# A change to a kernel

A Trainium2 kernel in Tile for eight cores. Each change is traced through the code before it is run; then its result is given, and at the end why.

## The inputs

From the reference program:

~~~python
kernel_name = 'mk_cond_resid_d2_seqx_r2_f672d7'
_drawn_inputs = setup_float32
def setup_float32(seed: int=0):
    np.random.seed(seed)
    _w = jnp.asarray
    def _rec_inputs():
        import jax
        import jax.numpy as jnp
        _rk = jax.random.key(0)
        x = -0.000125 + 0.9999 * jax.random.normal(jax.random.fold_in(_rk, 1), (16, 512, 512), jnp.float32)
        _lenS = 512 - jax.random.randint(jax.random.fold_in(_rk, 7), (16,), 0, max(1, 512 // 4) + 1, jnp.int32)
        _lenS2 = 512 - jax.random.randint(jax.random.fold_in(_rk, 8), (16,), 0, max(1, 512 // 4) + 1, jnp.int32)
        cond_1024 = -0.00493535 + 1.00056 * jax.random.normal(jax.random.fold_in(_rk, 11), (16, 512), jnp.float32)
        return (x, cond_1024)
    x, cond_1024 = _rec_inputs()
    def _L0_cond_setup():
        import jax, jax.numpy as jnp
        import numpy as np
        import math
        N, T, D, H = (64, 256, 512, 512)
        key = jax.random.key(0)
        k1, k2, k3, k4 = jax.random.split(key, 4)
        x = jax.random.normal(k1, (N, T, D), dtype=jnp.float32)
        h0 = jax.random.normal(k2, (N, H), dtype=jnp.float32)
        Wx = jax.random.normal(k3, (D, 4 * H), dtype=jnp.float32) / math.sqrt(D)
        Wh = jax.random.normal(k4, (H, 4 * H), dtype=jnp.float32) / math.sqrt(H)
        b = jnp.zeros((4 * H,), dtype=jnp.float32)
        return {'x': x, 'h0': h0, 'Wx': Wx, 'Wh': Wh, 'b': b}
    _L0_cond_all = _L0_cond_setup()
    _L0_cond_in = {k: v for k, v in _L0_cond_all.items() if k in ('Wx', 'Wh', 'b')}
    del _L0_cond_all
    def _L1_cond_setup():
        import jax, jax.numpy as jnp
        import numpy as np
        N, T, D, H = (128, 256, 512, 512)
        key = jax.random.key(0)
        k1, k2, k3, k4 = jax.random.split(key, 4)
        x = jax.random.normal(k1, (N, T, D), dtype=jnp.float32)
        h0 = jax.random.normal(k2, (N, H), dtype=jnp.float32)
        Wx = jax.random.normal(k3, (D, H), dtype=jnp.float32) / np.sqrt(D)
        Wh = jax.random.normal(k4, (H, H), dtype=jnp.float32) / np.sqrt(H)
        b = jnp.zeros((H,), dtype=jnp.float32)
        return {'x': x, 'h0': h0, 'Wx': Wx, 'Wh': Wh, 'b': b}
    _L1_cond_all = _L1_cond_setup()
    _L1_cond_in = {k: v for k, v in _L1_cond_all.items() if k in ('Wx', 'Wh', 'b')}
    del _L1_cond_all
    return {'x': x, 'cond_1024': cond_1024, 'L0_cond_Wx': _L0_cond_in['Wx'], 'L0_cond_Wh': _L0_cond_in['Wh'], 'L0_cond_b': _L0_cond_in['b'], 'L1_cond_Wx': _L1_cond_in['Wx'], 'L1_cond_Wh': _L1_cond_in['Wh'], 'L1_cond_b': _L1_cond_in['b']}
def setup_float32(seed=0):
    import zlib
    import numpy as np
    out = dict(_drawn_inputs(seed))
    spreads = {'L0_cond_b': (0.0, 0.1), 'L1_cond_b': (0.0, 0.1)}
    factors = {}
    for name, (base, spread) in spreads.items():
        noise = np.random.default_rng([zlib.crc32(name.encode()), seed]).standard_normal(out[name].shape)
        drawn = base * np.exp(spread * noise) if base else spread * noise
        out[name] = jnp.asarray(drawn.astype(out[name].dtype))
    for name, factor in factors.items():
        out[name] = (out[name] * factor).astype(out[name].dtype)
    return out
def setup_inputs():
    return {k: jnp.asarray(v).astype(jnp.bfloat16) for k, v in setup_float32(0).items()}
~~~

## The kernel

This version passes the check below.

~~~python
import concourse.bass as bass
import concourse.tile as tile
from concourse import mybir
from concourse.kernels.custom_comms.operand import get_peer_info
from concourse.libnrt import ArmIdentity
from concourse.masks import make_identity
AF = mybir.ActivationFunctionType
ALU = mybir.AluOpType
BF = mybir.dt.bfloat16
F32 = mybir.dt.float32
NB = 4
T = 512
XB = 32
NXB = T // XB
GROUPS = [32] * 14 + [16] * 3 + [8, 4, 4]
START = [sum(GROUPS[:i]) for i in range(len(GROUPS))]
NG = len(GROUPS)
PIECES = [(n,) for n in GROUPS[:-1]] + [(2, 1, 1)]
TAIL = sum(n <= 8 for n in GROUPS)
PB = [(0, 8), (8, 32)] + [(i * XB, (i + 1) * XB) for i in range(1, NXB)]
NPB = len(PB)
XCHUNKS = [(1, 4), (4, 8), (8, 12), (12, 16)]
ORDER = [
    ("g", 0, 0, 0), ("g", 0, 2, 0), ("f", 0, 0, 0), ("B", 0, 2, 0), ("g", 0, 1, 0), ("f", 0, 2, 0), ("B", 0, 1, 0),
    ("f", 0, 1, 0), ("f", 2, 0, 0), ("g", 2, 0, 0), ("f", 2, 1, 0), ("g", 2, 1, 0), ("g", 2, 2, 0), ("g", 1, 0, 0),
    ("B", 0, 3, 0), ("f", 2, 2, 0), ("f", 1, 2, 0), ("f", 1, 0, 0), ("f", 3, 0, 0), ("f", 3, 2, 0), ("g", 3, 0, 0),
    ("f", 2, 3, 0), ("f", 1, 3, 0), ("g", 3, 2, 0), ("f", 3, 1, 0), ("g", 1, 2, 0), ("f", 1, 1, 0), ("f", 3, 3, 0),
    ("g", 3, 1, 0), ("f", 0, 3, 0), ("g", 1, 1, 0), ("o", 2, 0, 0), ("o", 1, 0, 0), ("o", 3, 0, 0), ("o", 0, 0, 0),
    ("g", 2, 3, 0), ("g", 0, 3, 0), ("o", 2, 2, 0), ("g", 3, 3, 0), ("g", 1, 3, 0), ("o", 1, 2, 0), ("o", 0, 2, 0),
    ("o", 3, 2, 0), ("A", 0, 2, 1), ("o", 2, 3, 0), ("A", 0, 1, 1), ("o", 2, 1, 0), ("o", 1, 1, 0), ("A", 0, 0, 1),
    ("o", 0, 1, 0), ("o", 3, 1, 0), ("o", 3, 3, 0), ("o", 0, 3, 0), ("o", 1, 3, 0), ("A", 0, 3, 1), ("B", 0, 0, 1),
]
ACT_ORDER = [
    ("Ao", 3, -1), ("T", 3, -1), ("Af", 0, 0), ("Af", 2, 0), ("Ag", 0, 0), ("Ag", 2, 0), ("Af", 1, 0),
    ("Af", 3, 0), ("Ag", 1, 0), ("Ao", 0, 0), ("T", 0, 0), ("T", 2, 0), ("Ag", 3, 0), ("Ao", 2, 0),
    ("T", 1, 0), ("Ao", 1, 0),
]
DVE_ORDER = [
    ("H", 1, -1), ("H", 3, -1), ("M", 0, 0), ("M", 2, 0), ("S", 0, 0), ("S", 2, 0), ("M", 1, 0),
    ("M", 3, 0), ("S", 1, 0), ("H", 0, 0), ("S", 3, 0), ("H", 2, 0),
]
SLOT = {"g": 0, "i": 1, "f": 2, "o": 3}
RG = 4
COL = {"i": 0, "f": 512, "o": 1024, "g": 1536}
ARMS = 128
def input_shard_spec():
    return {
        "x": (("core_b", "hbm"), None, None),
        "cond_1024": (("core_b", "hbm"), None),
    }
class Streams:
    def __init__(self, tc, tag, engines):
        self.engines = engines
        self.sem = {e: tc.alloc_semaphore(f"{tag}_{e}") for e in engines}
        self.sems = list(self.sem.values())
        self.total = {}
        self.by = {}
        self.pos = {}
        self.ops = {e: [] for e in engines}
    def add(self, e, key, waits, fn, signal=True, sem=None, n=None):
        op = {"waits": waits, "fn": fn, "sem": None, "know": None}
        if signal:
            s = sem or self.sem[e]
            self.total[s] = self.total.get(s, 0) + 1
            self.by.setdefault(s, []).append(op)
            self.pos[key] = (s, n or self.total[s])
            op["sem"] = s
            op["n"] = n or self.total[s]
        self.ops[e].append(op)
    def reduce(self):
        at = {e: 0 for e in self.engines}
        know = {e: {} for e in self.engines}
        fired = {}
        makers = {}
        for s, ops in self.by.items():
            for op in ops:
                makers.setdefault((s, op["n"]), []).append(op)
        moved = True
        while moved:
            moved = False
            for e in self.engines:
                while at[e] < len(self.ops[e]):
                    op = self.ops[e][at[e]]
                    need = {}
                    for key in op["waits"]:
                        s, n = key[1:] if key[0] == "ext" else self.pos.get(key, (None, 0))
                        if n > 0:
                            need[s] = max(n, need.get(s, 0))
                    if any(s in self.total and fired.get(s, 0) < n for s, n in need.items()):
                        break
                    k = know[e]
                    new = {s: n for s, n in need.items() if n > k.get(s, 0)}
                    told = {}
                    for s, n in new.items():
                        for m in makers.get((s, n), []):
                            for s2, n2 in m["know"].items():
                                if s2 != s:
                                    told[s2] = max(n2, told.get(s2, 0))
                    op["need"] = [(s, n) for s, n in new.items() if told.get(s, 0) < n]
                    for s, n in list(new.items()) + list(told.items()):
                        k[s] = max(n, k.get(s, 0))
                    op["know"] = dict(k)
                    if op["sem"] is not None:
                        fired[op["sem"]] = fired.get(op["sem"], 0) + 1
                    at[e] += 1
                    moved = True
        assert all(at[e] == len(self.ops[e]) for e in self.engines), "the static orders deadlock"
    def emit(self, e):
        eng = self.engines[e]
        rank = {self.sem[o]: i for i, o in enumerate(("act", "pe", "dve"))}
        rank[self.sem[e]] = -1
        for op in self.ops[e]:
            items = sorted(op["need"], key=lambda it: rank.get(it[0], -2))
            for sem, n in items[:-1]:
                eng.wait_ge(sem, n)
            ins = op["fn"]()
            if items:
                ins.wait_op(items[-1][0], items[-1][1], "sem-ge")
            if op["sem"] is not None:
                ins.then_inc(op["sem"], 1)
def kernel(tc, ins, outs):
    nc = tc.nc
    pe, act, dve, pool, sp = nc.tensor, nc.scalar, nc.vector, nc.gpsimd, nc.sync
    out = outs[0]
    pid = nc.partition_id()
    with tc.sbuf_pool(name="sb", bufs=1) as sb, tc.psum_pool(name="ps", bufs=1) as ps, \
            tc.tile_pool(name="dram", bufs=1, space=bass.MemoryType.DRAM) as dr:
        Wh0 = sb.tile([128, 4, 2048], BF, name="Wh0")
        Wx0 = sb.tile([128, 4, 2048], BF, name="Wx0")
        Wh1 = sb.tile([128, 4, 512], BF, name="Wh1")
        Wx1 = sb.tile([128, 4, 512], BF, name="Wx1")
        ident = sb.tile([128, 128], BF, name="ident")
        ones = sb.tile([128, 128], BF, name="ones")
        b1m = sb.tile([128, 512], BF, name="b1m")
        b0r = sb.tile([16, 128], BF, name="b0r")
        c0r = sb.tile([NB, 512], BF, name="c0r")
        c0T = sb.tile([128, 4, NB], BF, name="c0T")
        xs0 = sb.tile([128, 512], BF, name="xs0")
        xs = sb.tile([128, NXB, 512], BF, name="xs")
        xT = sb.tile([128, NXB, 4, NB, XB], BF, name="xT")
        xW = sb.tile([128, T, 4, 16], BF, name="xW")
        Ht = sb.tile([128, T * 16], BF, name="Ht")
        x1 = [sb.tile([128, 32, 16], BF, name=f"x1_{i}") for i in range(2)]
        h1 = [sb.tile([128, 32, 16], BF, name=f"h1_{i}") for i in range(2)]
        y = [sb.tile([128, 4, NB, 32], BF, name=f"y_{i}") for i in range(2)]
        x1t = [sb.tile([128, 16, n], BF, name=f"x1t{i}") for i, n in enumerate(GROUPS[-TAIL:])]
        h1t = [sb.tile([128, 16, n], BF, name=f"h1t{i}") for i, n in enumerate(GROUPS[-TAIL:])]
        yt = [sb.tile([(4 if g < NG - TAIL else 16) * n, 512], BF, name=f"yt{g}") for g, n in enumerate(GROUPS)]
        gath = [dr.tile([3, 4 * n, 512], BF, name=f"gath{g}") for g, n in enumerate(GROUPS[:NG - TAIL])]
        GI = [[sb.tile([128, 24], F32, name=f"GI{j}{p}") for p in range(2)] for j in range(4)]
        FO = [[sb.tile([128, 2 * NB], F32, name=f"FO{j}{p}") for p in range(2)] for j in range(4)]
        Ct = [[sb.tile([128, 12], F32, name=f"C{j}{p}") for p in range(2)] for j in range(4)]
        Tt = [[sb.tile([128, NB], F32, name=f"T{j}{p}") for p in range(2)] for j in range(4)]
        zero = sb.tile([128, 512], BF, name="zero")
        B = [ps.tile([128, 512], F32, name=f"B{i}") for i in range(8)]
        act.dma_start(out=xs0[:], in_=ins["x"][:, 0:XB, :])
        act.dma_start(out=b0r[:], in_=ins["L0_cond_b"][:].rearrange("(m p) -> m p", p=128))
        act.dma_start(out=c0r[:], in_=ins["cond_1024"][:, :])
        make_identity(nc, ident[:])
        for j in range(4):
            for p in range(2):
                dve.memset(Ct[j][p][:], 0.0)
                dve.memset(GI[j][p][:], 0.0)
                dve.memset(GI[j][p][:].rearrange("p (d b three) -> p d b three", d=2, three=3)[:, 0, :, 1], 1.0)
                dve.memset(GI[j][p][:].rearrange("p (d b three) -> p d b three", d=2, three=3)[:, 1, :, 0], 1.0)
        pool.memset(ones[:], 1.0)
        pool.memset(b1m[:], 0.0)
        pool.memset(zero[:], 0.0)
        for k in range(4):
            pe.matmul(B[4][:, k * 128:(k + 1) * 128], xs0[:, k * 128:(k + 1) * 128], ident[:], start=True, stop=True)
        dve.tensor_copy(xT[:, 0].rearrange("p k b t -> p (k b t)"), B[4][:])
        dve.tensor_scalar_mul(b0r[0:4, :], b0r[0:4, :], 0.5)
        for k in range(4):
            pe.matmul(B[5][:, k * NB:(k + 1) * NB], c0r[:, k * 128:(k + 1) * 128], ident[0:NB, 0:NB], start=True, stop=True)
        dve.tensor_copy(c0T[:], B[5][:, 0:16].rearrange("p (k b) -> p k b", k=4))
        l0 = Streams(tc, "l0", {"pe": pe, "act": act, "dve": dve})
        both = [tc.alloc_semaphore(f"both{j}") for j in range(4)]
        l1 = Streams(tc, "l1", {"pe": pe, "act": act, "dve": dve})
        fin = tc.alloc_semaphore("fin")
        outsem = tc.alloc_semaphore("outsem")
        sent = tc.alloc_semaphore("sent")
        zsem = tc.alloc_semaphore("zsem")
        xsem = [tc.alloc_semaphore(f"xsem{i}") for i in range(len(XCHUNKS))]
        wsem = tc.alloc_semaphore("wsem")
        wxsem = [tc.alloc_semaphore(f"wxsem{i}") for i in range(4)]
        whsem = {g: tc.alloc_semaphore(f"whsem_{g}") for g in "ifog"}
        xwsem = [tc.alloc_semaphore(f"xwsem{i}") for i in range(NPB)]
        hsem = [[tc.alloc_semaphore(f"hsem{g}_{i}") for i in range(len(PIECES[g]))] for g in range(NG)]
        gsem = [tc.alloc_semaphore(f"gsem{g}") for g in range(NG)]
        at = {}
        for k in range(ARMS):
            arm = ArmIdentity(k, n=ARMS)
            at[arm.logical] = arm.pa
        PAIR, GATHER = 8, 16
        def hid(t, k):
            if t < 0:
                return c0T[:, k, :]
            return Ht[:, t * 16 + k * NB:t * 16 + (k + 1) * NB]
        def group(m, t):
            lo = t - (t - m * RG // 8) % RG
            return max(lo, 0), min(lo + RG, T)
        left = {}
        def l0_pe(ty, k, j, t):
            m = j if ty in "gA" else 4 + j
            lo, hi = group(m, t)
            bank = B[m]
            if ty in "AB":
                if t == lo:
                    free = ("Ag", j, t - 1) if ty == "A" else ("Ao", j, t - 1)
                    s0 = 0 if ty == "A" else 2 * NB
                    arrived = [("ext", xwsem[blk], PAIR) for blk, (b0, b1) in enumerate(PB) if b0 < hi and b1 > lo]
                    l0.add("pe", ("A", m, t), [free] + arrived, lambda: pe.matmul(
                        bank[:, 0:(hi - lo) * 2 * NB], ident[:], xW[:, lo:hi, j, s0:s0 + 2 * NB], start=True, stop=False, skip_group_check=True), signal=False)
                return
            free = {"g": ("Ag", j, t - 1), "f": ("Ao", j, t - 1), "o": ("Af", j, t)}[ty]
            left[(ty, j, t)] = left.get((ty, j, t), 0) + 1
            last = left[(ty, j, t)] == 4
            gates = {"g": "gi", "f": "f", "o": "o"}[ty]
            for n, g in enumerate(gates):
                c = COL[g] + j * 128
                d = ((t - lo) * 2 + SLOT[g] % 2) * NB
                fin_mm = last and n == len(gates) - 1
                end = fin_mm and t == hi - 1 and ty != "f"
                loaded = ("scale", k) if g == "i" else ("ext", whsem[g], 16)
                l0.add("pe", ("P" + ty, j, t), [("H", k, t - 1), free, loaded], lambda d=d, c=c, end=end: pe.matmul(
                    bank[:, d:d + NB], Wh0[:, k, c:c + 128], hid(t - 1, k), start=False, stop=end, skip_group_check=True), signal=fin_mm)
        def l0_ew(kind, j, t):
            p, q = t % 2, (t + 1) % 2
            gi = GI[j][p][:]
            by3 = gi.rearrange("p (d b three) -> p d b three", d=2, three=3)
            C3 = Ct[j][p][:].rearrange("p (b three) -> p b three", three=3)[:, :, 2]
            Cp = Ct[j][q][:].rearrange("p (b three) -> p b three", three=3)[:, :, 2]
            F, O, TT = FO[j][p][:, 0:NB], FO[j][p][:, NB:2 * NB], Tt[j][p]
            dg = (t - group(j, t)[0]) * 2 * NB
            df = (t - group(4 + j, t)[0]) * 2 * NB
            if kind == "Ag":
                dst = bass.AP(gi.tensor, gi.offset + 2, [gi.ap[0], [11, 2], [3, NB]])
                l0.add("act", (kind, j, t), [("Pg", j, t)], lambda: act.activation(
                    dst, B[j][:, dg:dg + 2 * NB].rearrange("p (d b) -> p d b", d=2), AF.Tanh), sem=both[j], n=2 * t + 2)
            elif kind == "Af":
                l0.add("act", (kind, j, t), [("Pf", j, t)], lambda: act.activation(F, B[4 + j][:, df:df + NB], AF.Sigmoid))
            elif kind == "Ao":
                l0.add("act", (kind, j, t), [("Po", j, t)], lambda: act.activation(O, B[4 + j][:, df + NB:df + 2 * NB], AF.Sigmoid))
            elif kind == "T":
                l0.add("act", (kind, j, t), [("S", j, t)], lambda: act.activation(TT[:], C3, AF.Tanh, scale=0.5))
            elif kind == "M":
                l0.add("dve", (kind, j, t), [("Af", j, t)], lambda: dve.tensor_tensor(by3[:, 1, :, 2], F, Cp, ALU.mult), sem=both[j], n=2 * t + 2)
            elif kind == "S":
                l0.add("dve", (kind, j, t), [("M", j, t), ("Ag", j, t)], lambda: dve.tensor_tensor_scan(
                    Ct[j][p][:], gi[:, 0:12], gi[:, 12:24], 0.0, ALU.mult, ALU.add))
            elif kind == "H":
                l0.add("dve", (kind, j, t), [("T", j, t), ("Ao", j, t)], lambda: dve.tensor_tensor(hid(t, j), O, TT[:], ALU.mult))
        for k in range(4):
            l0.add("dve", ("scale", k), [("ext", whsem["i"], 16)], lambda k=k: dve.tensor_scalar_mul(
                Wh0[:, k, 0:512], Wh0[:, k, 0:512], 0.5))
        for n in range(-2, T + 2):
            for ty, k, j, off in ORDER:
                if 0 <= n + off < T:
                    l0_pe(ty, k, j, n + off)
            for kind, j, off in ACT_ORDER + DVE_ORDER:
                if 0 <= n + off < T:
                    l0_ew(kind, j, n + off)
        for k in range(4):
            l1.add("dve", ("scale", k), [("ext", wxsem[k], 16)], lambda k=k: dve.tensor_scalar_mul(
                Wx0[:, k, 0:512], Wx0[:, k, 0:512], 0.5))
        def project(blk, j, k, gates):
            lo, hi = PB[blk]
            n = NB * (hi - lo)
            for g in gates:
                loaded = ("scale", k) if g == "i" else ("ext", wxsem[k], 16)
                c, d = COL[g] + j * 128, SLOT[g] * n
                last_mm = k == 3 and g == gates[-1]
                l1.add("pe", ("pp", blk, j), [loaded, ("tc", lo // XB)], lambda c=c, d=d, last_mm=last_mm: pe.matmul(
                    B[j][:, d:d + n], Wx0[:, k, c:c + 128], xT[:, lo // XB, k, :, lo % XB:lo % XB + hi - lo],
                    start=False, stop=last_mm, skip_group_check=True), signal=last_mm)
        def begin(blk, j):
            n = NB * (PB[blk][1] - PB[blk][0])
            sel = ident[0:16, 0:16].rearrange("p (g j) -> p j g", g=4)[:, j]
            for d, gates, m in ((0, 1, 3), (n, 1, 0), (2 * n, 2, 1)):
                l1.add("pe", None, [("ev", blk - 1, j)], lambda d=d, gates=gates, m=m: pe.matmul(
                    B[j][:, d:d + gates * n], b0r[:], sel[:, m:m + gates].unsqueeze(2).to_broadcast([16, gates, n]),
                    start=(d == 0), stop=False, skip_group_check=True), signal=False)
        def evacuate(blk, j):
            lo, hi = PB[blk]
            dst = xW[:, lo:hi, j, :].rearrange("p t c -> p c t")
            src = B[j][:, 0:16 * (hi - lo)].rearrange("p (c t) -> p c t", c=16)
            e, fn = ("act", act.copy) if j % 2 == 0 else ("dve", dve.tensor_copy)
            l1.add(e, ("ev", blk, j), [("pp", blk, j)], lambda: fn(dst, src))
        for blk, (lo, hi) in enumerate(PB):
            xb = lo // XB
            if xb > 0:
                ch = next(i for i, (c0, c1) in enumerate(XCHUNKS) if c0 <= xb < c1)
                bank = B[4 + xb % 2]
                for k in range(4):
                    l1.add("pe", ("tp", xb), [("ext", xsem[ch], 64), ("tc", xb - 2)], lambda bank=bank, k=k, xb=xb: pe.matmul(
                        bank[:, k * 128:(k + 1) * 128], xs[:, xb, k * 128:(k + 1) * 128], ident[:], start=True, stop=True), signal=(k == 3))
                l1.add("dve", ("tc", xb), [("tp", xb)], lambda bank=bank, xb=xb: dve.tensor_copy(
                    xT[:, xb].rearrange("p k b t -> p (k b t)"), bank[:]))
            if blk == 0:
                for j in range(4):
                    begin(blk, j)
                for k in range(4):
                    for j in range(4):
                        project(blk, j, k, "gfoi")
            else:
                for j in range(4):
                    begin(blk, j)
                    for k in range(4):
                        project(blk, j, k, "gfoi")
            for j in range(4):
                evacuate(blk, j)
        R = [B[0], B[1]]
        Y = [B[2], B[3]]
        free_banks = [("ext", wsem, 48), ("ev", NPB - 1, 2), ("ev", NPB - 1, 3)]
        def bias(bank, G, waits):
            for j in range(4):
                l1.add("pe", None, waits, lambda j=j: pe.matmul(
                    bank[:, 0:G * 16].rearrange("p (t c) -> p t c", c=16)[:, :, j * NB:(j + 1) * NB], b1m[:, j * 128:(j + 1) * 128],
                    ones[:, 0:G * NB].rearrange("p (t b) -> p t b", b=NB), start=(j == 0), stop=False, skip_group_check=True), signal=False)
        def inputs(bank, lo, n, src, waits, key):
            for j in range(4):
                for k in range(4):
                    l1.add("pe", key, waits, lambda j=j, k=k: pe.matmul(
                        bank[:, lo * 16:(lo + n) * 16].rearrange("p (t c) -> p t c", c=16)[:, :, j * NB:(j + 1) * NB],
                        Wx1[:, k, j * 128:(j + 1) * 128], src(k), start=False, stop=False, skip_group_check=True),
                        signal=(j == 3 and k == 3))
        def add_x(key, dst, t0, G, waits):
            blk, tb = divmod(t0, XB)
            l1.add("dve", key, waits, lambda: dve.tensor_tensor(
                dst.rearrange("p t (k b) -> p t k b", k=4),
                Ht[:, t0 * 16:(t0 + G) * 16].rearrange("p (t k b) -> p t k b", k=4, b=NB),
                xT[:, blk, :, :, tb:tb + G].rearrange("p k b t -> p t k b"), ALU.add))
        def step(t, bank, c, dst, waits):
            for j in range(4):
                for k in range(4):
                    l1.add("pe", ("r", t), [("h", t - 1)], lambda j=j, k=k: pe.matmul(
                        bank[:, c * 16 + j * NB:c * 16 + (j + 1) * NB], Wh1[:, k, j * 128:(j + 1) * 128],
                        state[t - 1][:, k * NB:(k + 1) * NB], start=False, stop=(j == 3 and k == 3), skip_group_check=True),
                        signal=(j == 3 and k == 3))
            l1.add("act", ("h", t), [("r", t)] + waits, lambda: act.activation(dst, bank[:, c * 16:(c + 1) * 16], AF.Tanh))
            state[t] = dst
        def finish_long(g):
            G, yg, Yb = GROUPS[g], y[g % 2], Y[g % 2]
            xg, hc = x1[g % 2][:, 0:G, :], h1[g % 2][:, 0:G, :]
            l1.add("dve", ("y", g), [("h", START[g] + G - 1), ("tr", g - 2)], lambda: dve.tensor_tensor(
                yg[:].rearrange("p k b t -> p k (b t)")[:, :, 0:NB * G].rearrange("p k (b t) -> p t k b", b=NB),
                xg.rearrange("p t (k b) -> p t k b", k=4),
                hc.rearrange("p t (k b) -> p t k b", k=4), ALU.add))
            for k in range(4):
                l1.add("pe", ("tr", g), [("y", g), ("cp", g - 2)], lambda k=k: pe.matmul(
                    Yb[0:NB * G, k * 128:(k + 1) * 128], yg[:, k].rearrange("p b t -> p (b t)")[:, 0:NB * G], ident[:],
                    start=True, stop=True, skip_group_check=True), signal=(k == 3))
            l1.add("dve", ("cp", g), [("tr", g)], lambda: dve.tensor_copy(yt[g][:], Yb[0:NB * G, :]))
        def finish_short(g):
            G = GROUPS[g]
            for buf, keys, done_ in ((x1t[g - NG], [("x1", g), ("cp", g - 2)], False), (h1t[g - NG], [("h", START[g] + G - 1)], True)):
                for k in range(4):
                    bk = (Y[g % 2], B[4 + g % 2])[k // 2]
                    l1.add("pe", (("tr_lo", g), ("tr", g))[k // 2], keys, lambda k=k, bk=bk, buf=buf, done_=done_: pe.matmul(
                        bk[0:NB * G, k % 2 * 128:(k % 2 + 1) * 128], buf[:, k * NB:(k + 1) * NB, :].rearrange("p b t -> p (b t)"), ident[:],
                        start=(not done_ and k % 2 == 0), stop=done_, skip_group_check=True), signal=(done_ and k % 2 == 1))
            l1.add("dve", ("cp_lo", g), [("tr_lo", g)], lambda: dve.tensor_copy(yt[g][0:NB * G, 0:256], Y[g % 2][0:NB * G, 0:256]))
            e = "act" if g == NG - 1 else "dve"
            l1.add(e, ("cp", g), [("tr", g)], lambda: (act.copy if g == NG - 1 else dve.tensor_copy)(
                yt[g][0:NB * G, 256:512], B[4 + g % 2][0:NB * G, 0:256]))
        state = {-1: c0T[:].rearrange("p k b -> p (k b)")}
        T1 = START[NG - TAIL]
        unfinished, piece = None, 0
        for g, (t0, G) in enumerate(zip(START, GROUPS)):
            if g == NG - TAIL - 1:
                for bank in B[6], B[7]:
                    bias(bank, T - T1, free_banks)
                    blk, tb = divmod(T1, XB)
                    inputs(bank, 0, T - T1, lambda k, blk=blk, tb=tb: xT[:, blk, k, :, tb:tb + T - T1].rearrange("p b t -> p t b"), [], None)
            if g < NG - TAIL:
                bank, xg, hc = R[g % 2], x1[g % 2], h1[g % 2]
                add_x(("x1", g), xg[:, 0:G, :], t0, G, [("ext", hsem[g][0], PAIR), ("pr", g - 2), ("y", g - 2)])
                bias(bank, G, [("h", START[g - 1] - 1 if g > 0 else -1)] + free_banks)
                inputs(bank, 0, G, lambda k, xg=xg, G=G: xg[:, 0:G, k * NB:(k + 1) * NB], [("x1", g)], ("pr", g))
                for tl in range(G):
                    step(t0 + tl, bank, tl, hc[:, tl, :], [("y", g - 2)])
                if g < NG - TAIL - 1:
                    finish_long(g)
                else:
                    unfinished = lambda g=g: finish_long(g)
                continue
            t = t0
            for n, sem in zip(PIECES[g], hsem[g]):
                bank = B[6 + piece % 2]
                piece += 1
                arrived = ("ext", sem, PAIR)
                add_x(("x1", g), x1t[g - NG].rearrange("p c t -> p t c")[:, t - t0:t - t0 + n, :], t, n, [arrived])
                inputs(bank, t - T1, n, lambda k, t=t, n=n: Ht[:, t * 16:(t + n) * 16].rearrange("p (t c) -> p t c", c=16)[:, :, k * NB:(k + 1) * NB],
                       [arrived], None)
                for i in range(n):
                    step(t, bank, t - T1, h1t[g - NG].rearrange("p c t -> p t c")[:, t - t0, :], [])
                    if unfinished:
                        unfinished()
                    unfinished = None
                    t += 1
            unfinished = lambda g=g: finish_short(g)
        unfinished()
        rest = [zero, Wh0, Wx0, Wh1, Wx1, ident, ones, b1m, b0r, c0T, xs, xT, xW, Ht] + x1 + h1 + x1t + h1t + y + B
        for j in range(4):
            for p in range(2):
                rest += [GI[j][p], FO[j][p], Ct[j][p], Tt[j][p]]
        done = {(fin, 5): rest}
        for g in range(NG):
            done[(outsem, g + 1)] = [yt[g]] + gath[g:g + 1]
        l0.reduce()
        l1.reduce()
        with tc.tile_critical(done=done):
            for name, eng in (("pe", pe), ("act", act), ("dve", dve)):
                with eng.If(pid >= 4):
                    l0.emit(name)
                with eng.If(pid < 4):
                    l1.emit(name)
                eng.drain().then_inc(fin, 1)
            Wx_v = ins["L0_cond_Wx"][:, :].rearrange("(k p) c -> p k c", p=128)
            Wh_v = ins["L0_cond_Wh"][:, :].rearrange("(k p) c -> p k c", p=128)
            sp.dma_start(out=Wx0[:, 0, :], in_=Wx_v[:, 0, :]).then_inc(wxsem[0], 16)
            with sp.If(pid >= 4):
                for g in "igfo":
                    sl = slice(COL[g], COL[g] + 512)
                    sp.dma_start(out=Wh0[:, :, sl], in_=Wh_v[:, :, sl]).then_inc(whsem[g], 16)
                for sem in [wxsem[0]] + list(whsem.values()):
                    sp.wait_ge(sem, 16)
            with sp.If(pid < 4):
                for q in range(1, 4):
                    sp.dma_start(out=Wx0[:, q, :], in_=Wx_v[:, q, :]).then_inc(wxsem[q], 16)
                for i, (lo, hi) in enumerate(XCHUNKS):
                    for b in range(NB):
                        sp.dma_start(out=xs[b * XB:(b + 1) * XB, lo:hi, :],
                                     in_=ins["x"][b, lo * XB:hi * XB, :].rearrange("(n t) d -> t n d", t=XB)).then_inc(xsem[i], 16)
                    if i == 0:
                        sp.dma_start(out=Wx1[:], in_=ins["L1_cond_Wx"][:, :].rearrange("(k p) c -> p k c", p=128)).then_inc(wsem, 16)
                        sp.dma_start(out=Wh1[:], in_=ins["L1_cond_Wh"][:, :].rearrange("(k p) c -> p k c", p=128)).then_inc(wsem, 16)
                        sp.dma_start(out=b1m[0:1, :], in_=ins["L1_cond_b"][:].unsqueeze(0)).then_inc(wsem, 16)
                for sem, n in [(q, 16) for q in wxsem] + [(q, 64) for q in xsem] + [(wsem, 48)]:
                    sp.wait_ge(sem, n)
            sp.drain().then_inc(fin, 1)
            for arm in pool.switch_core_id(n=ARMS):
                rank = arm.logical % 8
                chip = arm.logical - rank
                def send(dst, src, sem, to, engines):
                    peer = get_peer_info(arm.pa, at[chip + to])
                    mask = peer.peer_dma_mask
                    assert mask.bit_count() == engines, (arm, to, hex(mask))
                    pool.remote_dma(dst, src, remote_sem=sem, local_sem=sent, pid=peer.peer_pid,
                                    routing_id=peer.peer_routing_id, dma_engine_mask=mask)
                    return engines
                def clear():
                    if rank >= 4:
                        for g in range(NG):
                            pool.memset(yt[g][0:4 * GROUPS[g], :], 0.0)
                    for g in range(NG - TAIL, NG):
                        n = 4 * GROUPS[g]
                        pool.dma_start(out=yt[g][n:4 * n, :], in_=zero[0:3 * n, :]).then_inc(zsem, 16)
                    for g in range(NG - TAIL):
                        pool.dma_start(out=gath[g][:].rearrange("r p d -> p r d"),
                                       in_=zero[0:4 * GROUPS[g], :].unsqueeze(1).to_broadcast([4 * GROUPS[g], 3, 512])).then_inc(zsem, 16)
                    pool.wait_ge(zsem, 16 * NG)
                    pool.drain()
                total = 0
                if rank >= 4:
                    clear()
                    pool.sem_inc(outsem, NG)
                    for g, t0 in enumerate(START):
                        for n, sem in zip(PIECES[g], hsem[g]):
                            pool.wait_ge(l0.sem["dve"], max(l0.pos[("H", k, t0 + n - 1)][1] for k in range(4)))
                            sl = Ht[:, t0 * 16:(t0 + n) * 16]
                            total += send(sl, sl, sem, rank - 4, PAIR)
                            t0 += n
                else:
                    for blk, (lo, hi) in enumerate(PB):
                        pool.wait_ge(l1.sem["act"], l1.pos[("ev", blk, 2)][1])
                        pool.wait_ge(l1.sem["dve"], l1.pos[("ev", blk, 3)][1])
                        sl = xW[:, lo:hi].rearrange("p t j c -> p (t j c)")
                        total += send(sl, sl, xwsem[blk], rank + 4, PAIR)
                    if rank > 0:
                        clear()
                    for g in range(NG):
                        for key in ("cp_lo", g), ("cp", g):
                            if key in l1.pos:
                                pool.wait_ge(*l1.pos[key])
                        if rank == 0:
                            pool.wait_ge(gsem[g], 3 * GATHER)
                        else:
                            n = 4 * GROUPS[g]
                            dst = gath[g][rank - 1] if g < NG - TAIL else yt[g][rank * n:(rank + 1) * n, :]
                            total += send(dst, yt[g][0:n, :], gsem[g], 0, GATHER)
                        pool.sem_inc(outsem, 1)
                if total:
                    pool.wait_ge(sent, total)
            pool.drain().then_inc(fin, 1)
        for g, (t0, G) in enumerate(zip(START, GROUPS)):
            if g < NG - TAIL:
                for b in range(NB):
                    sp.dma_start(out=out[b, t0:t0 + G, :], in_=yt[g][b * G:(b + 1) * G, :])
                sp.dma_start(out=out[4:16, t0:t0 + G, :], in_=gath[g][:].rearrange("r (b t) d -> (r b) t d", b=NB))
            else:
                sp.dma_start(out=out[:, t0:t0 + G, :], in_=yt[g][:])
~~~

## The check

Each version is built for the chip and then run in the instruction-level simulator with its race detector on. The run must end, and the outputs must be finite and agree with the reference within bounds. A version can fail by a data race, a semaphore race, a deadlock, NaN or inf, wrong values, a read of memory that it has not written, or a refusal by the build. The simulator fills memory that was never written with NaN and refuses most reads of bytes that still belong to an earlier tile. Tile gives a tile its slot at its first write; tiles of one tag take their slots in the order in which the code first writes them, while other ready work may be reordered; a deadlock over slots is found when the kernel is built. The race detector takes semaphore waits and drains, with what follows from them, as order. Queue order serves between TensorE's matmuls and transposes, except in the row-tile case below; on another engine it does not order a compute instruction's write after an earlier compute instruction's read, whatever the distance. It also counts as data races, when nothing orders them, two engines on one PSUM bank and 32-partition quadrant, reads included; two matmuls from different row tiles of one tiling mode into one bank and quadrant; and two Pool instructions in which different Q7 cores both read or both write the same 16 partitions, the cores being counted from each operand's start partition. A wait on an engine's compute instruction covers its earlier compute instructions. Most reads of SBUF or PSUM bytes last written under another tensor's name are refused, padding included.

## Change 1, to the kernel above

~~~diff
--- before.py
+++ after.py
@@ -17,7 +17,7 @@
 NG = len(GROUPS)
 PIECES = [(n,) for n in GROUPS[:-1]] + [(2, 1, 1)]
 TAIL = sum(n <= 8 for n in GROUPS)
-PB = [(0, 8), (8, 32)] + [(i * XB, (i + 1) * XB) for i in range(1, NXB)]
+PB = [(0, 6), (6, 16), (16, 32)] + [(i * XB, (i + 1) * XB) for i in range(1, NXB)]
 NPB = len(PB)
 XCHUNKS = [(1, 4), (4, 8), (8, 12), (12, 16)]
 ORDER = [
@@ -134,6 +134,7 @@
         b1m = sb.tile([128, 512], BF, name="b1m")
         b0r = sb.tile([16, 128], BF, name="b0r")
         c0r = sb.tile([NB, 512], BF, name="c0r")
+        scratch = sb.tile([128, 16], BF, name="scratch")
         c0T = sb.tile([128, 4, NB], BF, name="c0T")
         xs0 = sb.tile([128, 512], BF, name="xs0")
         xs = sb.tile([128, NXB, 512], BF, name="xs")
@@ -155,7 +156,6 @@
         B = [ps.tile([128, 512], F32, name=f"B{i}") for i in range(8)]
         act.dma_start(out=xs0[:], in_=ins["x"][:, 0:XB, :])
         act.dma_start(out=b0r[:], in_=ins["L0_cond_b"][:].rearrange("(m p) -> m p", p=128))
-        act.dma_start(out=c0r[:], in_=ins["cond_1024"][:, :])
         make_identity(nc, ident[:])
         for j in range(4):
             for p in range(2):
@@ -170,9 +170,6 @@
             pe.matmul(B[4][:, k * 128:(k + 1) * 128], xs0[:, k * 128:(k + 1) * 128], ident[:], start=True, stop=True)
         dve.tensor_copy(xT[:, 0].rearrange("p k b t -> p (k b t)"), B[4][:])
         dve.tensor_scalar_mul(b0r[0:4, :], b0r[0:4, :], 0.5)
-        for k in range(4):
-            pe.matmul(B[5][:, k * NB:(k + 1) * NB], c0r[:, k * 128:(k + 1) * 128], ident[0:NB, 0:NB], start=True, stop=True)
-        dve.tensor_copy(c0T[:], B[5][:, 0:16].rearrange("p (k b) -> p k b", k=4))
         l0 = Streams(tc, "l0", {"pe": pe, "act": act, "dve": dve})
         both = [tc.alloc_semaphore(f"both{j}") for j in range(4)]
         l1 = Streams(tc, "l1", {"pe": pe, "act": act, "dve": dve})
@@ -182,6 +179,8 @@
         zsem = tc.alloc_semaphore("zsem")
         xsem = [tc.alloc_semaphore(f"xsem{i}") for i in range(len(XCHUNKS))]
         wsem = tc.alloc_semaphore("wsem")
+        c0sem = tc.alloc_semaphore("c0sem")
+        readysem = tc.alloc_semaphore("readysem")
         wxsem = [tc.alloc_semaphore(f"wxsem{i}") for i in range(4)]
         whsem = {g: tc.alloc_semaphore(f"whsem_{g}") for g in "ifog"}
         xwsem = [tc.alloc_semaphore(f"xwsem{i}") for i in range(NPB)]
@@ -199,7 +198,15 @@
         def group(m, t):
             lo = t - (t - m * RG // 8) % RG
             return max(lo, 0), min(lo + RG, T)
+        def initial(stream, keys):
+            for k in range(4):
+                stream.add("pe", "c0", [("ext", c0sem, 16)], lambda k=k: pe.matmul(
+                    B[5][:, k * NB:(k + 1) * NB], c0r[:, k * 128:(k + 1) * 128], ident[0:NB, 0:NB], start=True, stop=True), signal=(k == 3))
+            stream.add("dve", keys[0], ["c0"], lambda: dve.tensor_copy(c0T[:], B[5][:, 0:16].rearrange("p (k b) -> p k b", k=4)))
+            for key in keys[1:]:
+                stream.pos[key] = stream.pos[keys[0]]
         left = {}
+        initial(l0, [("H", k, -1) for k in range(4)] + [("Ao", 1, -1)])
         def l0_pe(ty, k, j, t):
             m = j if ty in "gA" else 4 + j
             lo, hi = group(m, t)
@@ -309,6 +316,7 @@
                         project(blk, j, k, "gfoi")
             for j in range(4):
                 evacuate(blk, j)
+        initial(l1, [("h", -1)])
         R = [B[0], B[1]]
         Y = [B[2], B[3]]
         free_banks = [("ext", wsem, 48), ("ev", NPB - 1, 2), ("ev", NPB - 1, 3)]
@@ -400,7 +408,7 @@
                     t += 1
             unfinished = lambda g=g: finish_short(g)
         unfinished()
-        rest = [zero, Wh0, Wx0, Wh1, Wx1, ident, ones, b1m, b0r, c0T, xs, xT, xW, Ht] + x1 + h1 + x1t + h1t + y + B
+        rest = [zero, Wh0, Wx0, Wh1, Wx1, ident, ones, b1m, b0r, c0r, scratch, c0T, xs, xT, xW, Ht] + x1 + h1 + x1t + h1t + y + B
         for j in range(4):
             for p in range(2):
                 rest += [GI[j][p], FO[j][p], Ct[j][p], Tt[j][p]]
@@ -411,23 +419,25 @@
         l1.reduce()
         with tc.tile_critical(done=done):
             for name, eng in (("pe", pe), ("act", act), ("dve", dve)):
+                with eng.If(pid < 4):
+                    l1.emit(name)
                 with eng.If(pid >= 4):
                     l0.emit(name)
-                with eng.If(pid < 4):
-                    l1.emit(name)
                 eng.drain().then_inc(fin, 1)
             Wx_v = ins["L0_cond_Wx"][:, :].rearrange("(k p) c -> p k c", p=128)
             Wh_v = ins["L0_cond_Wh"][:, :].rearrange("(k p) c -> p k c", p=128)
             sp.dma_start(out=Wx0[:, 0, :], in_=Wx_v[:, 0, :]).then_inc(wxsem[0], 16)
+            sp.dma_start(out=c0r[:], in_=ins["cond_1024"][:, :]).then_inc(c0sem, 16)
             with sp.If(pid >= 4):
                 for g in "igfo":
                     sl = slice(COL[g], COL[g] + 512)
                     sp.dma_start(out=Wh0[:, :, sl], in_=Wh_v[:, :, sl]).then_inc(whsem[g], 16)
-                for sem in [wxsem[0]] + list(whsem.values()):
+                for sem in [wxsem[0], c0sem] + list(whsem.values()):
                     sp.wait_ge(sem, 16)
             with sp.If(pid < 4):
                 for q in range(1, 4):
                     sp.dma_start(out=Wx0[:, q, :], in_=Wx_v[:, q, :]).then_inc(wxsem[q], 16)
+                sp.wait_ge(sent, 2 * PAIR)
                 for i, (lo, hi) in enumerate(XCHUNKS):
                     for b in range(NB):
                         sp.dma_start(out=xs[b * XB:(b + 1) * XB, lo:hi, :],
@@ -436,7 +446,7 @@
                         sp.dma_start(out=Wx1[:], in_=ins["L1_cond_Wx"][:, :].rearrange("(k p) c -> p k c", p=128)).then_inc(wsem, 16)
                         sp.dma_start(out=Wh1[:], in_=ins["L1_cond_Wh"][:, :].rearrange("(k p) c -> p k c", p=128)).then_inc(wsem, 16)
                         sp.dma_start(out=b1m[0:1, :], in_=ins["L1_cond_b"][:].unsqueeze(0)).then_inc(wsem, 16)
-                for sem, n in [(q, 16) for q in wxsem] + [(q, 64) for q in xsem] + [(wsem, 48)]:
+                for sem, n in [(q, 16) for q in wxsem + [c0sem]] + [(q, 64) for q in xsem] + [(wsem, 48)]:
                     sp.wait_ge(sem, n)
             sp.drain().then_inc(fin, 1)
             for arm in pool.switch_core_id(n=ARMS):
@@ -472,6 +482,7 @@
                             total += send(sl, sl, sem, rank - 4, PAIR)
                             t0 += n
                 else:
+                    total += send(scratch[:], zero[:, 0:16], readysem, rank + 4, PAIR)
                     for blk, (lo, hi) in enumerate(PB):
                         pool.wait_ge(l1.sem["act"], l1.pos[("ev", blk, 2)][1])
                         pool.wait_ge(l1.sem["dve"], l1.pos[("ev", blk, 3)][1])
~~~

### Trace

1. The hunks in order:
- `PB` starts with (0,6), (6,16), (16,32), so `NPB` goes from 17 to 18. This touches `xwsem`, the send loop and B[0..3].
- A new SBUF tile `scratch` takes [128,16] bf16, 32 bytes of data a partition.
- The ACT load of `c0r`, its four matmuls into B[5] and the copy to `c0T` go away before the critical section.
- New semaphores are `c0sem` and `readysem`.
- `initial` puts the matmuls and copy in a stream: first in `l0`, after the blocks in `l1`.
- `rest` gains `c0r` and `scratch`.
- The `pid < 4` block comes first for each engine.
- SP loads `c0r` with `c0sem`. Its final waits gain `c0sem`.
- SP in the `pid < 4` arm gains `sp.wait_ge(sent, 2 * PAIR)`, before the `xs` loads.
- Pool on ranks 0 to 3 first sends `zero[:, 0:16]` to `scratch` on rank + 4, raising `readysem` there and `sent` here.

2. `PB`. Block 0 has n = 24 columns per gate, so each bank uses 96. Block 1 has n = 40 and uses 160. Block 2 has n = 64 and uses 256. Blocks 3 to 17 have n = 128 and use 512, one full bank. `lo % XB` gives 0, 6 and 16 for the first three, all inside `xT[:, 0]`. `xb > 0` skips the transposes for all three, and `("tc", 0)` has no position, because `xT[:, 0]` was written before the critical section. `begin` waits on `("ev", blk - 1, j)` before it reuses a bank.
A group of `l0` straddling step 6 is [4,8), or a shifted one such as [3,7). Its `arrived` list takes every block with `b0 < hi and b1 > lo`, so both blocks are awaited. The steps 0 to 512 are covered without a gap. This hunk closes.

3. Is the initial state ready in `l0`? `c0r` is written by one SP DMA whose only increment is 16, and the PE matmuls wait `("ext", c0sem, 16)`. Only the fourth signals, and PE matmuls complete in order, so "c0" covers all four. DVE waits for it and writes `c0T`. The keys `("H", k, -1)` and `("Ao", 1, -1)` are mapped to that copy. The real loops add only t of 0 and up, so neither key is overwritten.
The first matmul into B[5] for the f and o gates waits on `("Ao", 1, -1)`, so DVE has finished with the bank. All step-0 recurrent matmuls wait on `("H", k, -1)`. This closes for `l0`.

4. In `l1`, is B[5] free when `initial` writes it? The last transpose there is xb = 15, since 4 + 15 % 2 = 5. DVE reads it in `("tc", 15)`. The PE instructions of `project` for block 17 wait on that key, and they precede "c0" in the PE stream, so PE cannot begin "c0" earlier. `("h", -1)` then maps to the copy, and `step(0, ...)` waits on it before reading `c0T`. Later writes to B[5] come in `finish_short`, whose `("x1", g)` wait is on a later DVE instruction, so they also follow the copy. B[5] closes.

5. Does the load of `c0r` sit before both arms? It is issued outside the `If`, so all cores have it, and each arm's final SP wait covers 16. The exchanged `If` blocks only change which is tested first; one of them runs on a core. No new stream cycle arises: "c0" depends on a DMA alone.

6. The new remote send. `zero` is memset by Pool before the critical section, so the source bytes exist. Source and destination have equal shape and dtype and are in SBUF, which DMA reaches. The destination `scratch` is read by nobody on either side, and no earlier tile's data is needed there. `readysem` on rank + 4 has no waiter. The sender waits for its own `sent` total at the end. Data in `scratch` therefore does no harm; whether the unwaited remote increment at the end matters is not shown by the printed lines.

7. Can `sp.wait_ge(sent, 2 * PAIR)` hang? `sent` gets 8 from the scratch send and 8 from block 0's send. Block 0 needs `Wx0`, whose four loads SP issues before this wait, and `xT[:, 0]`, which is ready. No `xs` chunk is needed until block 3. The sum of 16 is reached, so there is no deadlock.

8. Which increments can meet that wait? Each send contributes 8 increments from 8 DMA engines to the one semaphore `sent`. In order: scratch brings the total to 8, block 0 to 16, block 1 to 24, block 2 to 32. Pool issues block 1's send after
`pool.wait_ge(l1.sem["act"], l1.pos[("ev", blk, 2)][1])` and the DVE counterpart. Neither of those waits for the earlier sends to finish, and nothing in block 1's chain depends on SP passing the new wait: it reads `xT[:, 0]`, `Wx0`, `b0r` and `ident` only. Block 2 is the same.
So while SP waits for 16, increments of blocks 0, 1 and 2 may be outstanding together. A mixture such as 8 from scratch, 5 from block 0 and 3 from block 1 satisfies it. The Trainium skill says in the DMA page that completion is not FIFO, and that two in-flight DMAs sharing one semaphore can pass a wait before the earlier has landed.

9. Does an order elsewhere rescue it? Before the change, `sent` had one waiter, `pool.wait_ge(sent, total)`, at the full sum, which only all increments together can meet. The other DMA semaphores, the unwaited `readysem` apart, are likewise awaited at their full sums: `xsem` at 64 of 64, `wsem` at 48 of 48, `gsem` at 48 of 48, `xwsem` at 8 of 8. The engine streams' partial waits count increments of a single in-order engine, and `both` pairs two increments per step held apart by the recurrence.
The new wait is the only partial one on a semaphore raised by several unordered DMAs. Even treating each send as one increment, nothing orders the block 1 send after the SP wait, so 16 may be met by scratch plus block 1, or by block 0 plus block 1.

10. Does the early release touch data? The `xs` loads that follow do not read anything the sends write, so a premature pass gives no stale data and no wrong value. The fault is in the semaphore accounting itself, which the check counts separately.

11. Weighing: banks, initial state, block splitting and progress all close. The intermediate wait on `sent` does not, on any schedule: the later sends are unordered with it by construction. The unwaited `readysem` increment is a lesser, undecided matter of the same kind. The forecast is a semaphore race at the SP wait; the remaining doubt is whether the detector credits the same-queue sends with an order.

Verdict before the run: it fails with a semaphore race (chance of passing: 17 in 100).

### Result

The version failed with a semaphore race.

~~~text
concourse.bass_interp.WorkerRaceCondition: Worker process crashed during simulation: 1 (exit code 1), 2 (exit code 1), 3 (exit code 1), 4 (exit code 1)
Worker 1 raised bass_rust.SemaphoreRace: Pool (I-59715) increments semaphore 113 from 16 to 24 and is not ordered after SP (I-59319)'s wait for it >= 16, which can be met by Pool (I-59709) (incremented it to 8), Pool (I-59712) (incremented it to 16) and also by Pool (I-59712) (incremented it to 16) and this update: on hardware the wait may pass after either.
(The other workers' errors are in this exception's `raised`, and on stderr.)
~~~

## Trying a fix

Steps 8 and 9 found it. Semaphore 113 is `sent`: I-59709 is the scratch send (to 8), I-59712 block 0's (to 16), and block 1's raises it to 24. SP's added `sp.wait_ge(sent, 2 * PAIR)` at I-59319 counts the first two, so block 1's send must be ordered after those. Step 11's unwaited `readysem` is mended too.

~~~diff
--- before.py
+++ after.py
@@ -476,4 +476,5 @@
                     clear()
                     pool.sem_inc(outsem, NG)
+                    pool.wait_ge(readysem, PAIR)
                     for g, t0 in enumerate(START):
                         for n, sem in zip(PIECES[g], hsem[g]):
@@ -489,4 +490,6 @@
                         sl = xW[:, lo:hi].rearrange("p t j c -> p (t j c)")
                         total += send(sl, sl, xwsem[blk], rank + 4, PAIR)
+                        if blk == 0:
+                            pool.wait_ge(sent, total)
                     if rank > 0:
                         clear()
~~~

After block 0 `total` is 16, all that has been issued, so Pool passes only when both sends have finished. Every later increment of `sent` is then ordered after the two that SP counts. The `readysem` wait asks for 8 of 8, raised by a send that depends on nothing from the receiver, so neither wait closes a cycle. The remaining risk is a second fault hidden by the early stop, such as one around `scratch` or the moved initial state. Chance of passing: 86 in 100.

The patched version passed the check.

The run confirms that the two waits together pass the check; no chip ran the patched version. The Pool wait cures the fault, but gives up the overlap of block 1's send with the first two. "must be ordered after those" is too strong: order after SP's wait serves too, and a semaphore for the first two sends alone would need neither. No run had the `sent` repair without the `readysem` wait, so the need for the latter is not proven.

## Why change 1 failed

The rule for a partial wait on a semaphore that several sends raise is that an increment which it does not count must be ordered after the wait, or after the increments that it counts. The ground is in the Trainium skill's DMA page: transfers in flight on one semaphore can fill each other's counts. Before the change, `sent` had only `pool.wait_ge(sent, total)`, which needs every increment.

The released `xs` loads write nothing that a send reads. On a chip no wrong data would follow from an early pass, and only the checker objects.

The trace in hindsight. Step 8 decided it, and step 9 showed that the wait is the one partial wait of its kind. Two statements are too wide. Step 11 calls the later sends unordered with the wait, but this holds for blocks 1 and 2 only: from block 3 on a send needs an `xs` chunk, which SP loads after passing the wait. Step 8's eight increments for each send hold for the sends with `PAIR`, not for the later gather sends with `GATHER`. Neither changes the forecast. The result settles step 11's doubt: Pool's issue order earns the sends no order, so the patched version adds a Pool wait between block 0's send and block 1's. Step 6 left the unwaited `readysem` undecided, and it stays so. Step 4's claim that B[5] is safe fits the printed waits.

To carry over. When a change adds a wait for part of the count on a semaphore that several sends raise, check that each later send is ordered after that wait or after the sends that it counts, or that the awaited sends have a semaphore of their own whose full count is awaited.
